# Two-layer attention plus mixture-of-experts block in raw Bass: a five-engine pipeline with a shared stage order, counted semaphores and a three-slot PSUM ring

A Trainium2 kernel in raw Bass, reviewed for correctness before it was run.

## The reference

~~~python
import numpy as np
import jax
import jax.numpy as jnp
def _softmax(x, axis=-1):
    return jax.nn.softmax(x, axis=axis)
def _gelu(x):
    return jax.nn.gelu(x, approximate=True)
def _silu(x):
    return jax.nn.silu(x)
def _sigmoid(x):
    return jax.nn.sigmoid(x)
def _layernorm(x, axis=-1, eps=1e-05):
    m = jnp.mean(x, axis=axis, keepdims=True)
    v = jnp.var(x, axis=axis, keepdims=True)
    return (x - m) / jnp.sqrt(v + eps)
def _scatter_add(tgt, idx, src, axis=0):
    return tgt.at[idx].add(src)
def _segment_sum(src, seg, n):
    return jax.ops.segment_sum(src, seg, n)
kernel_name = 'mk_prb_d2_jaxref_r8_e9495f'
def setup_inputs(seed: int=0):
    np.random.seed(seed)
    _w = jnp.asarray
    def _L0_attn_setup():
        import jax, jax.numpy as jnp
        import numpy as np
        D = 128
        H = 16
        HD = D // H
        EPS = 1e-06
        def _rmsnorm(x, w):
            xf = x.astype(jnp.float32)
            var = jnp.mean(xf * xf, axis=-1, keepdims=True)
            return (w * (xf * jax.lax.rsqrt(var + EPS))).astype(x.dtype)
        key = jax.random.key(seed)
        ks = jax.random.split(key, 10)
        B, N = (2, 256)
        s = 0.02
        return {'x': jax.random.normal(ks[0], (B, N, D), jnp.float32), 'Wq': jax.random.normal(ks[1], (D, D + H), jnp.float32) * s, 'bq': jnp.zeros((D + H,), jnp.float32), 'Wk': jax.random.normal(ks[2], (D, D), jnp.float32) * s, 'bk': jnp.zeros((D,), jnp.float32), 'Wv': jax.random.normal(ks[3], (D, D), jnp.float32) * s, 'bv': jnp.zeros((D,), jnp.float32), 'Wo': jax.random.normal(ks[4], (D, D), jnp.float32) * s, 'bo': jnp.zeros((D,), jnp.float32), 'qn_w': jnp.ones((HD,), jnp.float32), 'kn_w': jnp.ones((HD,), jnp.float32)}
    _L0_attn_in = _L0_attn_setup()
    def _L0_ffn_setup():
        import jax, jax.numpy as jnp
        import numpy as np
        B, S, D = (2, 256, 128)
        E, K, F = (16, 2, 64)
        FS = 128
        key = jax.random.key(seed)
        ks = jax.random.split(key, 8)
        def w(k, shape, fan_in):
            return jax.random.normal(k, shape, jnp.float32) / np.sqrt(fan_in).astype(np.float32)
        return {'x': jax.random.normal(ks[0], (B, S, D), jnp.float32), 'Wr': w(ks[1], (D, E), D), 'Wg': w(ks[2], (E, D, F), D), 'Wu': w(ks[3], (E, D, F), D), 'Wd': w(ks[4], (E, F, D), F), 'Sg': w(ks[5], (D, FS), D), 'Su': w(ks[6], (D, FS), D), 'Sd': w(ks[7], (FS, D), FS)}
    _L0_ffn_in = _L0_ffn_setup()
    def _L1_attn_setup():
        import jax, jax.numpy as jnp
        import numpy as np
        NUM_HEADS = 16
        key = jax.random.key(seed)
        kx, kq, kk, kv = jax.random.split(key, 4)
        N, S, D = (2, 512, 128)
        scale = 1.0 / np.sqrt(D)
        x = jax.random.normal(kx, (N, S, D), dtype=jnp.float32)
        Wq = jax.random.normal(kq, (D, D), dtype=jnp.float32) * scale
        Wk = jax.random.normal(kk, (D, D), dtype=jnp.float32) * scale
        Wv = jax.random.normal(kv, (D, D), dtype=jnp.float32) * scale
        return {'x': x, 'Wq': Wq, 'Wk': Wk, 'Wv': Wv}
    _L1_attn_in = _L1_attn_setup()
    def _L1_ffn_setup():
        import jax, jax.numpy as jnp
        import numpy as np
        E = 8
        TOPK = 2
        def _moe_forward(x, Wg, W1, W2, W3):
            B, S, D = x.shape
            xt = x.reshape(-1, D)
            T = xt.shape[0]
            logits = xt @ Wg.T
            scores = jax.nn.softmax(logits, axis=-1)
            w, idx = jax.lax.top_k(scores, TOPK)
            w = w / (w.sum(axis=-1, keepdims=True) + 1e-20)
            cw = jnp.zeros((T, E), xt.dtype).at[jnp.arange(T)[:, None], idx].add(w)
            h = jax.nn.silu(jnp.einsum('td,ehd->teh', xt, W1)) * jnp.einsum('td,ehd->teh', xt, W3)
            out = jnp.einsum('teh,edh->ted', h, W2)
            y = jnp.einsum('te,ted->td', cw, out)
            return y.reshape(B, S, D)
        key = jax.random.key(seed)
        k0, k1, k2, k3, k4 = jax.random.split(key, 5)
        B, S, D, H = (1, 256, 128, 352)
        scale = 0.02
        x = jax.random.normal(k0, (B, S, D), jnp.float32)
        Wg = jax.random.normal(k1, (E, D), jnp.float32) * scale
        W1 = jax.random.normal(k2, (E, H, D), jnp.float32) * scale
        W2 = jax.random.normal(k3, (E, D, H), jnp.float32) * scale
        W3 = jax.random.normal(k4, (E, H, D), jnp.float32) * scale
        return {'x': x, 'Wg': Wg, 'W1': W1, 'W2': W2, 'W3': W3}
    _L1_ffn_in = _L1_ffn_setup()
    _d = {'L0_attn_x': _L0_attn_in['x'], 'L0_attn_Wq': _L0_attn_in['Wq'], 'L0_attn_bq': _L0_attn_in['bq'], 'L0_attn_Wk': _L0_attn_in['Wk'], 'L0_attn_bk': _L0_attn_in['bk'], 'L0_attn_Wv': _L0_attn_in['Wv'], 'L0_attn_bv': _L0_attn_in['bv'], 'L0_attn_Wo': _L0_attn_in['Wo'], 'L0_attn_bo': _L0_attn_in['bo'], 'L0_attn_qn_w': _L0_attn_in['qn_w'], 'L0_attn_kn_w': _L0_attn_in['kn_w'], 'L0_ffn_Wr': _L0_ffn_in['Wr'], 'L0_ffn_Wg': _L0_ffn_in['Wg'], 'L0_ffn_Wu': _L0_ffn_in['Wu'], 'L0_ffn_Wd': _L0_ffn_in['Wd'], 'L0_ffn_Sg': _L0_ffn_in['Sg'], 'L0_ffn_Su': _L0_ffn_in['Su'], 'L0_ffn_Sd': _L0_ffn_in['Sd'], 'L1_attn_Wq': _L1_attn_in['Wq'], 'L1_attn_Wk': _L1_attn_in['Wk'], 'L1_attn_Wv': _L1_attn_in['Wv'], 'L1_ffn_Wg': _L1_ffn_in['Wg'], 'L1_ffn_W1': _L1_ffn_in['W1'], 'L1_ffn_W2': _L1_ffn_in['W2'], 'L1_ffn_W3': _L1_ffn_in['W3']}
    _x0 = _d['L0_attn_x']
    _d['L0_attn_x'] = jax.random.normal(jax.random.fold_in(jax.random.key(seed), 1), (4, 512, 128), dtype=_x0.dtype)
    del _x0
    return _d
def reference(L0_attn_x, L0_attn_Wq, L0_attn_bq, L0_attn_Wk, L0_attn_bk, L0_attn_Wv, L0_attn_bv, L0_attn_Wo, L0_attn_bo, L0_attn_qn_w, L0_attn_kn_w, L0_ffn_Wr, L0_ffn_Wg, L0_ffn_Wu, L0_ffn_Wd, L0_ffn_Sg, L0_ffn_Su, L0_ffn_Sd, L1_attn_Wq, L1_attn_Wk, L1_attn_Wv, L1_ffn_Wg, L1_ffn_W1, L1_ffn_W2, L1_ffn_W3):
    def _L0_attn_ref(x, Wq, bq, Wk, bk, Wv, bv, Wo, bo, qn_w, kn_w):
        import jax, jax.numpy as jnp
        import numpy as np
        D = 128
        H = 16
        HD = D // H
        EPS = 1e-06
        def _rmsnorm(x, w):
            xf = x.astype(jnp.float32)
            var = jnp.mean(xf * xf, axis=-1, keepdims=True)
            return (w * (xf * jax.lax.rsqrt(var + EPS))).astype(x.dtype)
        B, N, _ = x.shape
        qg = x @ Wq + bq
        Q, gate = (qg[..., :D], qg[..., D:])
        K = x @ Wk + bk
        V = x @ Wv + bv
        Q = Q.reshape(B, N, H, HD).transpose(0, 2, 1, 3)
        K = K.reshape(B, N, H, HD).transpose(0, 2, 1, 3)
        V = V.reshape(B, N, H, HD).transpose(0, 2, 1, 3)
        Q = _rmsnorm(Q, qn_w)
        K = _rmsnorm(K, kn_w)
        scores = jnp.einsum('bhqd,bhkd->bhqk', Q, K) / jnp.sqrt(jnp.float32(HD))
        attn = jax.nn.softmax(scores.astype(jnp.float32), axis=-1).astype(Q.dtype)
        out = jnp.einsum('bhqk,bhkd->bhqd', attn, V)
        out = out.transpose(0, 2, 1, 3)
        out = out * jax.nn.sigmoid(gate)[..., None]
        out = out.reshape(B, N, D)
        return out @ Wo + bo
    def _L0_ffn_ref(x, Wr, Wg, Wu, Wd, Sg, Su, Sd):
        import jax, jax.numpy as jnp
        import numpy as np
        B, S, D = (2, 256, 128)
        E, K, F = (16, 2, 64)
        FS = 128
        b, s, d = x.shape
        T = b * s
        xf = x.reshape(T, d)
        shared = jax.nn.silu(xf @ Sg) * (xf @ Su) @ Sd
        probs = jax.nn.softmax(xf @ Wr, axis=-1)
        topk_p, topk_i = jax.lax.top_k(probs, K)
        n_exp = Wr.shape[1]
        cw = jnp.zeros((T, n_exp), x.dtype).at[jnp.arange(T)[:, None], topk_i].add(topk_p)
        def step(acc, ew):
            wg, wu, wd, c = ew
            y = jax.nn.silu(xf @ wg) * (xf @ wu) @ wd
            return (acc + y * c[:, None], None)
        routed, _ = jax.lax.scan(step, jnp.zeros_like(xf), (Wg, Wu, Wd, cw.T))
        return (routed + shared).reshape(b, s, d)
    def _L1_attn_ref(x, Wq, Wk, Wv):
        import jax, jax.numpy as jnp
        import numpy as np
        NUM_HEADS = 16
        N, S, D = x.shape
        H = NUM_HEADS
        hd = D // H
        q = (x @ Wq.T).reshape(N, S, H, hd).transpose(0, 2, 1, 3)
        k = (x @ Wk.T).reshape(N, S, H, hd).transpose(0, 2, 1, 3)
        v = (x @ Wv.T).reshape(N, S, H, hd).transpose(0, 2, 1, 3)
        energy = jnp.einsum('nhqd,nhkd->nhqk', q, k)
        attn = jax.nn.softmax(energy / jnp.sqrt(jnp.float32(hd)), axis=3)
        out = jnp.einsum('nhql,nhld->nhqd', attn, v)
        return out.transpose(0, 2, 1, 3).reshape(N, S, D)
    def _L1_ffn_ref(x, Wg, W1, W2, W3):
        import jax, jax.numpy as jnp
        import numpy as np
        E = 8
        TOPK = 2
        def _moe_forward(x, Wg, W1, W2, W3):
            B, S, D = x.shape
            xt = x.reshape(-1, D)
            T = xt.shape[0]
            logits = xt @ Wg.T
            scores = jax.nn.softmax(logits, axis=-1)
            w, idx = jax.lax.top_k(scores, TOPK)
            w = w / (w.sum(axis=-1, keepdims=True) + 1e-20)
            cw = jnp.zeros((T, E), xt.dtype).at[jnp.arange(T)[:, None], idx].add(w)
            h = jax.nn.silu(jnp.einsum('td,ehd->teh', xt, W1)) * jnp.einsum('td,ehd->teh', xt, W3)
            out = jnp.einsum('teh,edh->ted', h, W2)
            y = jnp.einsum('te,ted->td', cw, out)
            return y.reshape(B, S, D)
        return _moe_forward(x, Wg, W1, W2, W3)
    x = L0_attn_x
    xn = _layernorm(x, axis=-1)
    x = x + _L0_attn_ref(xn, L0_attn_Wq, L0_attn_bq, L0_attn_Wk, L0_attn_bk, L0_attn_Wv, L0_attn_bv, L0_attn_Wo, L0_attn_bo, L0_attn_qn_w, L0_attn_kn_w) + _L0_ffn_ref(xn, L0_ffn_Wr, L0_ffn_Wg, L0_ffn_Wu, L0_ffn_Wd, L0_ffn_Sg, L0_ffn_Su, L0_ffn_Sd)
    xn = _layernorm(x, axis=-1)
    x = x + _L1_attn_ref(xn, L1_attn_Wq, L1_attn_Wk, L1_attn_Wv) + _L1_ffn_ref(xn, L1_ffn_Wg, L1_ffn_W1, L1_ffn_W2, L1_ffn_W3)
    return x
_drawn_inputs = setup_inputs
def setup_inputs(seed=0):
    import zlib
    import numpy as np
    out = dict(_drawn_inputs(seed))
    spreads = {'L0_attn_bq': (0.0, 0.8),
     'L0_attn_bk': (0.0, 0.8),
     'L0_attn_bv': (0.0, 0.653),
     'L0_attn_bo': (0.0, 0.1),
     'L0_attn_qn_w': (1.0, 0.6),
     'L0_attn_kn_w': (1.0, 0.6)}
    factors = {'L0_attn_Wq': 8.0,
     'L0_attn_Wk': 8.0,
     'L0_attn_Wv': 8.0,
     'L0_attn_Wo': 5.08,
     'L1_ffn_Wg': 8.0,
     'L1_ffn_W1': 8.0,
     'L1_ffn_W2': 8.0,
     'L1_ffn_W3': 8.0,
     'L1_attn_Wq': 2.84,
     'L1_attn_Wk': 2.796}
    for name, (base, spread) in spreads.items():
        noise = np.random.default_rng([zlib.crc32(name.encode()), seed]).standard_normal(out[name].shape)
        drawn = base * np.exp(spread * noise) if base else spread * noise
        out[name] = jnp.asarray(drawn.astype(out[name].dtype))
    for name, factor in factors.items():
        out[name] = (out[name] * factor).astype(out[name].dtype)
    return out
~~~

## The kernel

A first version; none has passed the check yet.

The kernel runs both transformer layers for four sequences, each layer as one block whose engines walk the same generated list of stages inside a loop over the batch. PSUM is a ring of three two-bank slots plus one bank for attention output and one for the feed-forward sum. Counted semaphores with starting credits express slot reuse and buffer depth. Scores are computed from three-way bf16 splits of Q and K stacked on the contraction axis, with the negated row maximum added as three more rows. The expert chunks are interleaved with the attention stages to keep TensorE busy.

~~~python
import concourse.bass as bass
from concourse import mybir
from contextlib import ExitStack
F32 = mybir.dt.float32
BF16 = mybir.dt.bfloat16
ACT = mybir.ActivationFunctionType
ALU = mybir.AluOpType
AXIS = mybir.AxisListType
B, N, D = 4, 512, 128
H, HD = 16, 8
P = 128
J = N // P
G, HG = 4, 4
VW = 32
STACK = 6 * HD
MAXROWS = 3
SLOTS = 3
BANK = 512
R = 3
LN_EPS = 1e-5
RMS_EPS = 1e-6
SCALE = float(HD) ** -0.5
NOT_THERE = -1.0
TAKEN = -2.0
class Tally:
    def __init__(self, nc, ctx, name, per, credit=0):
        self.sem = ctx.enter_context(nc.semaphore(name))
        self.per, self.credit = per, credit
    def at(self, i, k):
        return i * self.per + (self.credit + k)
def stages(layer):
    C = layer["chunks"]
    first_of = layer["expert_start"]
    out = [("LN",), ("XT",), ("QK",)]
    gu = []
    for c in range(C):
        one = []
        if layer["n"] == 1:
            if c == 0:
                one.append(("BC", 0))
            one.append(("GU", c))
            if c in first_of and first_of[c] + 1 < layer["E"]:
                one.append(("BC", first_of[c] + 1))
        else:
            one.append(("GU", c))
            if c >= 1:
                one.append(("BC", c - 1))
        if c >= 2:
            one.append(("DN", c - 2))
        gu.append(one)
    if layer["n"] == 0:
        out += [("SQ",), ("VG",), *gu[0], ("MS",)]
        done = 1
    else:
        out += [("VG",)]
        done = 0
    out += [("RT",), ("CW",)]
    lead = layer["lead"]
    for c in range(done, lead):
        out += gu[c]
    done = lead
    shares = layer["shares"]
    assert lead + sum(shares) == C, (lead, shares, C)
    for r in range(G + 2):
        mine = []
        if r < G:
            mine += [((u + 0.3) / 8, [("M", r, u)]) for u in range(8)]
        if 1 <= r <= G:
            g = r - 1
            mine += [(0.12, [("NT", g)])]
            for j in range(J):
                for half in range(2):
                    st = [("E", g, j, half)]
                    if half:
                        st.append(("PV", g, j))
                    mine.append((0.4 + 0.6 * (2 * j + half) / 8, st))
        if r >= 2:
            mine += [(0.05, [("AT", r - 2)])]
        for s in range(shares[r]):
            mine.append(((s + 0.1) / shares[r], gu[done]))
            done += 1
        mine.sort(key=lambda x: x[0])
        for _, st in mine:
            out += st
    out += [("DN", C - 2), ("DN", C - 1)]
    if layer["n"] == 0:
        out += [("OT",), ("OY",)]
    out += [("YT",), ("FIN",)]
    return out
FILLS = {"XT", "QK", "VG", "MS", "CW", "BC", "GU", "M", "NT", "E", "AT", "OT", "YT"}
def layer_block(nc, layer, x_all, hbm):
    n, E, C = layer["n"], layer["E"], layer["chunks"]
    VGW = layer["vgw"]
    order = stages(layer)
    ring = {}
    for stage in order:
        if stage[0] in FILLS:
            ring[stage] = len(ring)
    uses = [sum(1 for k in ring.values() if k % SLOTS == s) for s in range(SLOTS)]
    with ExitStack() as ctx:
        def sb(name, shape, dt=F32):
            return ctx.enter_context(nc.sbuf_tensor(f"{name}_{n}", shape, dt))
        w_att = sb("w_att", [P, layer["att_cols"]])
        w_gate = sb("w_gate", [P, layer["hidden"]])
        w_up = sb("w_up", [P, layer["hidden"]])
        w_down = sb("w_down", [P, C, D])
        wq, wk = w_att[:, 0:D], w_att[:, D:2 * D]
        wvg = w_att[:, 2 * D:2 * D + VGW]
        ident = sb("ident", [P, P])
        ident_b = sb("ident_b", [P, P], BF16)
        select = sb("select", [3 * E, 8 * P], BF16)
        select_f = sb("select_f", [3 * E, 8 * P])
        if n == 0:
            wo = w_att[:, 2 * D + VGW:3 * D + VGW]
            cols = sb("cols", [P, 6])
            bias_vg = sb("bias_vg", [P, D + H])
            head_mean = sb("head_mean", [P, P])
            squares = sb("squares", [P, 2, N])
            rinv = sb("rinv", [P, 2, N])
            qk_raw = sb("qk_raw", [P, 2, N])
            gate = sb("gate", [P, J, H])
            gate_sig = sb("gate_sig", [P, J, H])
            attT = sb("attT", [P, N])
            upc = sb("upc", [P, R, N])
            rest = squares
        else:
            rest = sb("rest", [P, 2, N])
            xe = sb("xe", [P, 2, N])
            out_sb = sb("out_sb", [P, J, D])
        stats = sb("stats", [P, J, 6])
        mv = sb("mv", [P, J, 2])
        rstd = sb("rstd", [P, J])
        var_eps = sb("var_eps", [P, J])
        minus_half = sb("minus_half", [P, 1])
        xn = sb("xn", [P, J, D])
        xnT = sb("xnT", [P, N])
        qk = sb("qk", [P, 2, N])
        parts = sb("parts", [P, 3, 2, N], BF16)
        q_stack = sb("q_stack", [STACK + MAXROWS, H, N], BF16)
        k_stack = sb("k_stack", [64, H, N], BF16)
        v = sb("v", [P, J, H, VW])
        logits = sb("logits", [P, J, E])
        lmax = sb("lmax", [P, J])
        probs = sb("probs", [P, J, E + 6])
        psum_ = sb("prob_sum", [P, J])
        top8 = sb("top8", [P, J, 8])
        top2 = sb("top2", [P, J, 8])
        marked = sb("marked", [P, J, E + 6])
        cw = sb("cw", [P, J, E])
        cw_rest = sb("cw_rest", [P, J, E])
        cw_parts = sb("cw_parts", [P, J, 3, E], BF16)
        cwT = sb("cwT", [3 * E, N], BF16)
        mx = sb("mx", [P, G, HG, J])
        mx_neg = sb("mx_neg", [P, J, HG])
        mx_rest = sb("mx_rest", [P, J, HG])
        mx_parts = sb("mx_parts", [P, G, J, 3, HG], BF16)
        mxT = sb("mxT", [3 * HG, G, N], BF16)
        probsT = sb("probsT", [P, J, HG, N])
        pv_sb = sb("pv_sb", [P, 2, N])
        inv = sb("inv", [P, J, HG])
        inv2 = sb("inv2", [P, J, HG])
        att = sb("att", [P, J, D])
        th = sb("th", [P, R, N])
        up = sb("up", [P, R, N])
        act = sb("act", [P, R, N])
        hid = sb("hid", [P, R, N])
        y_sb = sb("y_sb", [P, N])
        slot = [ctx.enter_context(nc.psum_tensor(f"slot{s}_{n}", [P, 2 * BANK], F32)) for s in range(SLOTS)]
        pv_ps = ctx.enter_context(nc.psum_tensor(f"pv_ps_{n}", [P, BANK], F32))
        y_ps = ctx.enter_context(nc.psum_tensor(f"y_ps_{n}", [P, BANK], F32))
        def tally(name, per, credit=0):
            return Tally(nc, ctx, f"{name}_{n}", per, credit)
        full = [tally(f"full{s}", uses[s]) for s in range(SLOTS)]
        free = [tally(f"free{s}", uses[s], 1) for s in range(SLOTS)]
        loaded = [ctx.enter_context(nc.semaphore(f"loaded{k}_{n}")) for k in range(4)]
        consts_set = ctx.enter_context(nc.semaphore(f"consts_set_{n}"))
        sel_set = ctx.enter_context(nc.semaphore(f"sel_set_{n}"))
        ln_done = tally("ln_done", 1)
        var_done = tally("var_done", 1)
        rstd_done = tally("rstd_done", 1)
        qkraw_done = tally("qkraw_done", 1)
        sq_done = tally("sq_done", 1)
        qk_done = tally("qk_done", 2)
        hi_done = tally("hi_done", 1)
        parts_done = tally("parts_done", 1)
        parts_out = tally("parts_out", 16, 16)
        stack_in = tally("stack_in", 12 * 16)
        v_done = tally("v_done", J)
        logits_done = tally("logits_done", 1)
        gate_raw = tally("gate_raw", 1)
        gate_tanh = tally("gate_tanh", 1)
        exp_routed = tally("exp_routed", 1)
        cw_done = tally("cw_done", 1)
        cwp_done = tally("cwp_done", 1)
        actgu = tally("actgu", 2 * C)
        h_done = tally("h_done", C, R)
        h_used = tally("h_used", C, R)
        mxp_done = tally("mxp_done", G)
        mx_out = [tally(f"mx_out{g}", 16) for g in range(G)]
        mx_in = [tally(f"mx_in{g}", 16) for g in range(G)]
        p_used = tally("p_used", G * J, J)
        pv_full = tally("pv_full", G)
        pv_out = tally("pv_out", G, 1)
        y_full = tally("y_full", 1)
        y_out = tally("y_out", 1, 1)
        out_done = tally("out_done", 1)
        out_dma = tally("out_dma", 16, 16)
        dve_chain = tally("dve_chain", layer["dve_chain"])
        pool_chain = tally("pool_chain", layer["pool_chain"])
        def chunk_rows(c):
            return 96 if n == 1 and c % 3 == 2 else P
        def chunk_col(c):
            return (c // 3) * 352 + (c % 3) * P if n == 1 else c * P
        def s_of(stage):
            return ring[stage] % SLOTS
        def wait_full(eng, i, stage):
            eng.wait_ge(full[s_of(stage)].sem, full[s_of(stage)].at(i, ring[stage] // SLOTS + 1))
        def wait_free(eng, i, stage):
            eng.wait_ge(free[s_of(stage)].sem, free[s_of(stage)].at(i, ring[stage] // SLOTS))
        def wait_emptied(eng, i, stage):
            eng.wait_ge(free[s_of(stage)].sem, free[s_of(stage)].at(i, ring[stage] // SLOTS + 1))
        def wait(eng, t, i, k):
            eng.wait_ge(t.sem, t.at(i, k))
        block = ctx.enter_context(nc.Block())
        @block.sync
        def _(sp):
            if n == 0:
                sp.dma_start(x_all[:], hbm["x"].rearrange("(t p) d -> p t d", p=P)).then_inc(loaded[0], 16)
                sp.dma_start(ident[:], hbm["ident"]).then_inc(loaded[0], 16)
                sp.dma_start(cols[:], hbm["cols"]).then_inc(loaded[0], 16)
                sp.dma_start(bias_vg[:], hbm["bias_vg"].partition_broadcast(P)).then_inc(loaded[0], 16)
                sp.dma_start(head_mean[:], hbm["head_mean"]).then_inc(loaded[0], 16)
            else:
                sp.dma_start(ident[:], hbm["ident"]).then_inc(loaded[0], 16)
            sp.dma_start(w_att[:], hbm["att"]).then_inc(loaded[0], 16)
            sp.dma_start(select_f[:], hbm["select"]).then_inc(loaded[1], 16)
            sp.dma_start(w_gate[:], hbm["gate"]).then_inc(loaded[2], 16)
            sp.dma_start(w_up[:], hbm["up"]).then_inc(loaded[2], 16)
            if n == 0:
                sp.dma_start(w_down[:], hbm["down"]).then_inc(loaded[3], 16)
            else:
                for part in range(3):
                    rows = min(P, 352 - part * P)
                    sp.dma_start(w_down[0:rows, part:C:3, :],
                                 hbm["down"][:, part * P:part * P + rows, :].rearrange("e f d -> f e d"))\
                      .then_inc(loaded[3], 16)
            sp.wait_ge(consts_set, 5)
            with sp.Fori(0, B, 1) as i:
                for stage in order:
                    kind = stage[0]
                    if kind == "RT":
                        wait(sp, parts_done, i, 1)
                        sp.dma_start(hbm["parts"][i].rearrange("k a p t -> p (k a) t"),
                                     parts[:].rearrange("p k a t -> p (k a) t")).then_inc(parts_out.sem, 16)
                        wait(sp, parts_out, i, 16)
                        wait(sp, p_used, i, 0)
                        for r, part in enumerate((0, 0, 0, 1, 1, 2)):
                            sp.dma_start(q_stack[r * HD:(r + 1) * HD, :, :],
                                         hbm["parts"][i, part, 0].rearrange("(d h) t -> d h t", h=H))\
                              .then_inc(stack_in.sem, 16)
                        for r, part in enumerate((0, 1, 2, 0, 1, 0)):
                            sp.dma_start(k_stack[r * HD:(r + 1) * HD, :, :],
                                         hbm["parts"][i, part, 1].rearrange("(d h) t -> d h t", h=H))\
                              .then_inc(stack_in.sem, 16)
                    elif kind == "NT":
                        g = stage[1]
                        wait_emptied(sp, i, stage)
                        sp.dma_start(hbm["maxima"][i, g], mxT[:, g, :]).then_inc(mx_out[g].sem, 16)
                        wait(sp, mx_out[g], i, 16)
                        sp.dma_start(q_stack[STACK:STACK + MAXROWS, g * HG:(g + 1) * HG, :],
                                     hbm["maxima"][i, g].rearrange("(a h) t -> a h t", h=HG))\
                          .then_inc(mx_in[g].sem, 16)
                    elif kind == "FIN" and n == 1:
                        wait(sp, out_done, i, 1)
                        sp.dma_start(hbm["out"][i].rearrange("(t p) d -> p t d", p=P), out_sb[:])\
                          .then_inc(out_dma.sem, 16)
            if n == 1:
                sp.wait_ge(out_dma.sem, out_dma.at(B - 1, 16))
        @block.tensor
        def _(pe):
            pe.wait_ge(loaded[0], 96 if n == 0 else 32)
            pe.wait_ge(consts_set, 5)
            pe.wait_ge(sel_set, 2)
            waited_weights = [False]
            pe.wait_ge(loaded[2], 32)
            pe.wait_ge(loaded[3], 16 if n == 0 else 48)
            with pe.Fori(0, B, 1) as i:
                for stage in order:
                    kind = stage[0]
                    if stage in ring:
                        ps = slot[s_of(stage)]
                        filled = full[s_of(stage)].sem
                        wait_free(pe, i, stage)
                    if kind == "XT":
                        wait(pe, ln_done, i, 1)
                        for j in range(J):
                            last = nc.tensor.transpose(ps[:, j * P:(j + 1) * P], xn[:, j, :], ident[:])
                        last.then_inc(filled, 1)
                    elif kind == "QK":
                        wait_emptied(pe, i, ("XT",))
                        nc.tensor.matmul(ps[:, 0:N], wq, xnT[:], start=True, stop=True)
                        nc.tensor.matmul(ps[:, BANK:BANK + N], wk, xnT[:], start=True, stop=True)\
                            .then_inc(filled, 1)
                    elif kind == "VG":
                        for j in range(J):
                            c0 = (j // 2) * BANK + (j % 2) * VGW
                            last = nc.tensor.matmul(ps[:, c0:c0 + VGW], xnT[:, j * P:(j + 1) * P], wvg,
                                                    start=True, stop=True)
                        last.then_inc(filled, 1)
                    elif kind == "MS":
                        wait(pe, sq_done, i, 1)
                        for a in range(2):
                            last = nc.tensor.matmul(ps[:, a * BANK:a * BANK + N], head_mean[:], squares[:, a, :],
                                                    start=True, stop=True)
                        last.then_inc(filled, 1)
                    elif kind == "CW":
                        wait(pe, cwp_done, i, 1)
                        psb = ps[:, 0:BANK].bitcast(BF16)
                        for j in range(J):
                            last = nc.tensor.transpose(psb[0:3 * E, j * P:(j + 1) * P],
                                                       cw_parts[:, j].rearrange("p a e -> p (a e)"), ident_b[:])
                        last.then_inc(filled, 1)
                    elif kind == "BC":
                        e = stage[1]
                        if e == 0:
                            wait_emptied(pe, i, ("CW",))
                        nc.tensor.matmul(ps[:, 0:N], select[:, e * P:(e + 1) * P], cwT[:],
                                         start=True, stop=True).then_inc(filled, 1)
                    elif kind == "GU":
                        c = stage[1]
                        rows, c0 = chunk_rows(c), chunk_col(c)
                        moving = xnT[:]
                        if n == 1:
                            wait_emptied(pe, i, ("BC", c // 3))
                            moving = xe[:, (c // 3) % 2, :]
                        nc.tensor.matmul(ps[0:rows, 0:N], w_gate[:, c0:c0 + rows], xnT[:], start=True, stop=True)
                        nc.tensor.matmul(ps[0:rows, BANK:BANK + N], w_up[:, c0:c0 + rows], moving,
                                         start=True, stop=True).then_inc(filled, 1)
                    elif kind == "DN":
                        c = stage[1]
                        rows = chunk_rows(c)
                        if c == 0:
                            wait(pe, y_out, i, 0)
                        wait(pe, h_done, i, c + 1)
                        last = nc.tensor.matmul(y_ps[:, 0:N], w_down[0:rows, c, :], hid[0:rows, c % R, :],
                                                start=(c == 0), stop=(c == C - 1 and n == 1))
                        last.then_inc(h_used.sem, 1)
                    elif kind == "M":
                        g, u = stage[1], stage[2]
                        if (g, u) == (0, 0):
                            wait(pe, stack_in, i, 12 * 16)
                        h, j0 = g * HG + u // 2, 2 * (u % 2)
                        for a in range(2):
                            last = nc.tensor.matmul(ps[:, a * BANK:a * BANK + N],
                                                    q_stack[0:STACK, h, (j0 + a) * P:(j0 + a + 1) * P],
                                                    k_stack[0:STACK, h, :], start=True, stop=True)
                        last.then_inc(filled, 1)
                    elif kind == "NT":
                        g = stage[1]
                        wait(pe, mxp_done, i, g + 1)
                        psb = ps[:, 0:BANK].bitcast(BF16)
                        for j in range(J):
                            last = nc.tensor.transpose(psb[0:3 * HG, j * P:(j + 1) * P],
                                                       mx_parts[:, g, j].rearrange("p a h -> p (a h)"), ident_b[:])
                        last.then_inc(filled, 1)
                    elif kind == "E":
                        g, j, half = stage[1:]
                        if j == 0 and half == 0:
                            wait(pe, mx_in[g], i, 16)
                        for a in range(2):
                            h = g * HG + 2 * half + a
                            last = nc.tensor.matmul(ps[:, a * BANK:a * BANK + N],
                                                    k_stack[0:STACK + MAXROWS, h, j * P:(j + 1) * P],
                                                    q_stack[:, h, :], start=True, stop=True)
                        last.then_inc(filled, 1)
                    elif kind == "PV":
                        g, j = stage[1:]
                        if (g, j) == (0, 0):
                            wait(pe, v_done, i, J)
                        if j == 0:
                            wait(pe, pv_out, i, g)
                        wait_emptied(pe, i, ("E", g, j, 0))
                        wait_emptied(pe, i, ("E", g, j, 1))
                        for a in range(HG):
                            last = nc.tensor.matmul(pv_ps[a * VW:(a + 1) * VW, 0:N], v[:, j, g * HG + a, :],
                                                    probsT[:, j, a, :], start=(j == 0), stop=(j == J - 1),
                                                    skip_group_check=True)
                        last.then_inc(p_used.sem, 1)
                    elif kind == "AT":
                        g = stage[1]
                        wait(pe, pv_out, i, g + 1 - 0)
                        for j in range(J):
                            last = nc.tensor.transpose(ps[:, j * P:(j + 1) * P],
                                                       pv_sb[:, g % 2, j * P:(j + 1) * P], ident[:])
                        last.then_inc(filled, 1)
                    elif kind == "OT":
                        wait_emptied(pe, i, ("AT", G - 1))
                        for j in range(J):
                            last = nc.tensor.transpose(ps[:, j * P:(j + 1) * P], att[:, j, :], ident[:])
                        last.then_inc(filled, 1)
                    elif kind == "OY":
                        wait_emptied(pe, i, ("OT",))
                        nc.tensor.matmul(y_ps[:, 0:N], wo, attT[:], start=False, stop=True).then_inc(y_full.sem, 1)
                    elif kind == "YT":
                        wait(pe, y_out, i, 1)
                        for j in range(J):
                            last = nc.tensor.transpose(ps[:, j * P:(j + 1) * P], y_sb[:, j * P:(j + 1) * P], ident[:])
                        last.then_inc(filled, 1)
        @block.scalar
        def _(sc):
            if n == 0:
                sc.wait_ge(loaded[0], 96)
            with sc.Fori(0, B, 1) as i:
                for stage in order:
                    kind = stage[0]
                    if stage in ring:
                        ps = slot[s_of(stage)]
                        freed = free[s_of(stage)].sem
                    if kind == "XT":
                        wait_full(sc, i, stage)
                        nc.scalar.activation(xnT[:], ps[:, 0:N], ACT.Copy).then_inc(freed, 1)
                    elif kind == "QK":
                        wait_full(sc, i, stage)
                        if n == 0:
                            nc.scalar.activation(qk_raw[:, 0, :], ps[:, 0:N], ACT.Identity,
                                                 bias=cols[:, 0:1]).then_inc(qkraw_done.sem, 1)
                            nc.scalar.activation(qk_raw[:, 1, :], ps[:, BANK:BANK + N], ACT.Identity,
                                                 bias=cols[:, 1:2]).then_inc(freed, 1)
                        else:
                            nc.scalar.activation(qk[:], ps[:].rearrange("p (a t) -> p a t", a=2), ACT.Copy)\
                                .then_inc(freed, 1)
                            wait_emptied(sc, i, stage)
                            wait(sc, parts_out, i, 0)
                            nc.scalar.activation(parts[:, 0], qk[:], ACT.Copy).then_inc(hi_done.sem, 1)
                    elif kind == "MS" and n == 0:
                        wait_full(sc, i, stage)
                        nc.scalar.activation(rinv[:].rearrange("p a t -> p (a t)"), ps[:], ACT.Sqrt, bias=cols[:, 5:6])\
                            .then_inc(freed, 1)
                        wait(sc, qk_done, i, 2)
                        wait(sc, parts_out, i, 0)
                        nc.scalar.activation(parts[:, 0], qk[:], ACT.Copy).then_inc(hi_done.sem, 1)
                    elif kind == "RT":
                        if n == 0:
                            wait(sc, gate_raw, i, 1)
                            nc.scalar.activation(gate_sig[:], gate[:], ACT.Tanh, scale=0.5)\
                                .then_inc(gate_tanh.sem, 1)
                        wait(sc, logits_done, i, 1)
                        nc.scalar.activation(probs[:, :, 0:E], logits[:], ACT.Exp).then_inc(exp_routed.sem, 1)
                    elif kind == "CW":
                        wait_full(sc, i, stage)
                        nc.scalar.activation(cwT[:], ps[:, 0:BANK].bitcast(BF16)[0:3 * E, 0:N], ACT.Copy)\
                            .then_inc(freed, 1)
                    elif kind == "GU":
                        c = stage[1]
                        rows = chunk_rows(c)
                        wait_full(sc, i, stage)
                        wait(sc, h_done, i, c + 1 - R)
                        nc.scalar.activation(up[0:rows, c % R, :], ps[0:rows, BANK:BANK + N], ACT.Copy, scale=0.5)\
                            .then_inc(actgu.sem, 1)
                        nc.scalar.activation(th[0:rows, c % R, :], ps[0:rows, 0:N], ACT.Tanh, scale=0.5)\
                            .then_inc(actgu.sem, 1)
                    elif kind == "NT":
                        g = stage[1]
                        wait_full(sc, i, stage)
                        nc.scalar.activation(mxT[:, g, :], ps[:, 0:BANK].bitcast(BF16)[0:3 * HG, 0:N], ACT.Copy)\
                            .then_inc(freed, 1)
                    elif kind == "E":
                        g, j, half = stage[1:]
                        wait_full(sc, i, stage)
                        if half == 0:
                            wait(sc, p_used, i, g * J + j + 1 - J)
                        nc.scalar.activation(probsT[:, j, 2 * half:2 * half + 2, :],
                                             ps[:].rearrange("p (a t) -> p a t", a=2), ACT.Exp, scale=SCALE)\
                            .then_inc(freed, 1)
                        if j == J - 1 and half == 1:
                            sc.wait_ge(p_used.sem, p_used.at(i, (g + 1) * J))
                            nc.scalar.activation(pv_sb[:, g % 2, :], pv_ps[:], ACT.Copy).then_inc(pv_out.sem, 1)
                    elif kind == "OT":
                        wait_full(sc, i, stage)
                        nc.scalar.activation(attT[:], ps[:, 0:N], ACT.Copy).then_inc(freed, 1)
                    elif kind == "YT":
                        if n == 0:
                            wait(sc, y_full, i, 1)
                            nc.scalar.activation(y_sb[:], y_ps[:], ACT.Identity, bias=cols[:, 4:5])\
                                .then_inc(y_out.sem, 1)
                        else:
                            wait(sc, h_used, i, C)
                            nc.scalar.activation(y_sb[:], y_ps[:], ACT.Copy).then_inc(y_out.sem, 1)
        @block.vector
        def _(ve):
            used = [0]
            def link(i, ins):
                used[0] += 1
                ins.then_inc(dve_chain.sem, 1)
                wait(ve, dve_chain, i, used[0])
            nc.vector.memset(minus_half[:], -0.5).then_inc(consts_set, 1)
            nc.vector.memset(v[:], 1.0).then_inc(consts_set, 1)
            nc.vector.memset(k_stack[32:64], 1.0).then_inc(consts_set, 1)
            nc.vector.memset(probs[:], NOT_THERE).then_inc(consts_set, 1)
            nc.vector.memset(top2[:], NOT_THERE).then_inc(consts_set, 1)
            ve.wait_ge(loaded[0], 96 if n == 0 else 32)
            nc.vector.tensor_copy(ident_b[:], ident[:]).then_inc(sel_set, 1)
            ve.wait_ge(loaded[1], 16)
            nc.vector.tensor_copy(select[:], select_f[:]).then_inc(sel_set, 1)
            ve.wait_ge(consts_set, 5)
            with ve.Fori(0, B, 1) as i:
                for stage in order:
                    kind = stage[0]
                    if stage in ring:
                        ps = slot[s_of(stage)]
                        freed = free[s_of(stage)].sem
                    if kind == "LN":
                        for j in range(J):
                            last = nc.vector.bn_stats(stats[:, j, :], x_all[:, bass.ds(i * J + j, 1), :].rearrange("p a d -> p (a d)"))
                        link(i, last)
                        for j in range(J):
                            last = nc.vector.bn_aggr(mv[:, j, :], stats[:, j, :])
                        link(i, last)
                        nc.vector.tensor_scalar(var_eps[:], mv[:, :, 1], LN_EPS, None, ALU.add).then_inc(var_done.sem, 1)
                        wait(ve, rstd_done, i, 1)
                        for j in range(J):
                            last = nc.vector.tensor_scalar(xn[:, j, :], x_all[:, bass.ds(i * J + j, 1), :].rearrange("p a d -> p (a d)"),
                                                           mv[:, j, 0:1], rstd[:, j:j + 1], ALU.subtract, ALU.mult)
                        last.then_inc(ln_done.sem, 1)
                    elif kind == "VG":
                        wait_full(ve, i, stage)
                        wait(ve, p_used, i, 0)
                        for j in range(J):
                            c0 = (j // 2) * BANK + (j % 2) * VGW
                            pv = ps[:, c0:c0 + D].rearrange("p (h d) -> p h d", h=H)
                            if n == 0:
                                ins = nc.vector.tensor_tensor(v[:, j, :, 0:HD], pv,
                                                              bias_vg[:, 0:D].rearrange("p (h d) -> p h d", h=H), ALU.add)
                            else:
                                ins = nc.vector.tensor_copy(v[:, j, :, 0:HD], pv)
                            ins.then_inc(v_done.sem, 1)
                        both = ps[:].rearrange("p (a t) -> p a t", a=2)[:, :, 0:2 * VGW].rearrange("p a (b w) -> p a b w", b=2)
                        lg4 = logits[:].rearrange("p (a b) e -> p a b e", a=2)
                        if n == 0:
                            bg = bias_vg[:, D:D + H].unsqueeze(1).unsqueeze(1).broadcast_to([P, 2, 2, H])
                            nc.vector.tensor_tensor(gate[:].rearrange("p (a b) e -> p a b e", a=2), both[:, :, :, D:D + H],
                                                    bg, ALU.add).then_inc(gate_raw.sem, 1)
                            wait(ve, gate_raw, i, 1)
                        nc.vector.tensor_copy(lg4, both[:, :, :, VGW - E:VGW]).then_inc(freed, 1)
                        wait_emptied(ve, i, stage)
                    elif kind == "MS":
                        wait_emptied(ve, i, stage)
                        link(i, nc.vector.reciprocal(rinv[:], rinv[:]))
                        for a in range(2):
                            nc.vector.scalar_tensor_tensor(out=qk[:, a, :], in0=qk_raw[:, a, :], scalar=cols[:, 2 + a:3 + a],
                                                           in1=rinv[:, a, :], op0=ALU.mult, op1=ALU.mult)\
                                .then_inc(qk_done.sem, 1)
                    elif kind == "RT":
                        link(i, nc.vector.tensor_reduce(lmax[:], logits[:], AXIS.X, ALU.max))
                        nc.vector.tensor_tensor(logits[:], logits[:], lmax[:].unsqueeze(2).broadcast_to([P, J, E]),
                                                ALU.subtract).then_inc(logits_done.sem, 1)
                        p = probs[:, :, 0:E]
                        wait(ve, exp_routed, i, 1)
                        link(i, nc.vector.tensor_reduce(psum_[:], p, AXIS.X, ALU.add))
                        link(i, nc.vector.reciprocal(psum_[:], psum_[:]))
                        link(i, nc.vector.tensor_tensor(p, p, psum_[:].unsqueeze(2).broadcast_to([P, J, E]), ALU.mult))
                        for j in range(J):
                            last = nc.vector.max(top8[:, j, :], probs[:, j, 0:E])
                        link(i, last)
                        link(i, nc.vector.tensor_copy(top2[:, :, 0:2], top8[:, :, 0:2]))
                        for j in range(J):
                            last = nc.vector.match_replace(marked[:, j, :], top2[:, j, :], probs[:, j, :], TAKEN)
                        link(i, last)
                        c_in = nc.vector.scalar_tensor_tensor(out=cw[:], in0=marked[:, :, 0:E], scalar=(NOT_THERE + TAKEN) / 2,
                                                              in1=p, op0=ALU.is_lt, op1=ALU.mult)
                        if n == 0:
                            c_in.then_inc(cw_done.sem, 1)
                            wait(ve, gate_tanh, i, 1)
                            link(i, nc.vector.tensor_scalar(gate_sig[:], gate_sig[:], 1.0, 0.5, ALU.add, ALU.mult))
                        else:
                            link(i, c_in)
                            link(i, nc.vector.tensor_tensor(psum_[:], top8[:, :, 0], top8[:, :, 1], ALU.add))
                            link(i, nc.vector.tensor_scalar(psum_[:], psum_[:], 1e-20, None, ALU.add))
                            link(i, nc.vector.reciprocal(psum_[:], psum_[:]))
                            nc.vector.tensor_tensor(cw[:], cw[:], psum_[:].unsqueeze(2).broadcast_to([P, J, E]), ALU.mult)\
                                .then_inc(cw_done.sem, 1)
                    elif kind == "BC":
                        e = stage[1]
                        wait_full(ve, i, stage)
                        if n == 1:
                            nc.vector.tensor_tensor(xe[:, e % 2, :], xnT[:], ps[:, 0:N], ALU.mult).then_inc(freed, 1)
                        else:
                            c = e + 1
                            wait(ve, h_done, i, c + 1 - R)
                            nc.vector.tensor_tensor(upc[:, c % R, :], up[:, c % R, :], ps[:, 0:N], ALU.mult)\
                                .then_inc(freed, 1)
                    elif kind == "GU":
                        c = stage[1]
                        rows = chunk_rows(c)
                        wait(ve, actgu, i, 2 * (c + 1))
                        wait(ve, h_done, i, c + 1 - R)
                        wait_full(ve, i, stage)
                        nc.vector.scalar_tensor_tensor(out=act[0:rows, c % R, :], in0=th[0:rows, c % R, :], scalar=1.0,
                                                       in1=ps[0:rows, 0:N], op0=ALU.add, op1=ALU.mult)\
                            .then_inc(freed, 1)
                    elif kind == "M":
                        g, u = stage[1], stage[2]
                        hh, j0 = u // 2, 2 * (u % 2)
                        wait_full(ve, i, stage)
                        nc.vector.tensor_reduce(mx[:, g, hh, j0:j0 + 2], ps[:].rearrange("p (a t) -> p a t", a=2),
                                                AXIS.X, ALU.max).then_inc(freed, 1)
                    elif kind == "AT":
                        g = stage[1]
                        wait_full(ve, i, stage)
                        src = ps[:, 0:N].rearrange("p (j h c) -> p j h c", j=J, h=HG)
                        link(i, nc.vector.reciprocal(inv[:], src[:, :, :, HD]))
                        use = inv
                        if n == 0:
                            link(i, nc.vector.tensor_tensor(inv2[:], inv[:], gate_sig[:, :, g * HG:(g + 1) * HG], ALU.mult))
                            use = inv2
                        dst = att[:, :, g * HG * HD:(g + 1) * HG * HD].rearrange("p j (h d) -> p j h d", h=HG)
                        nc.vector.tensor_tensor(dst, src[:, :, :, 0:HD], use[:].unsqueeze(3).broadcast_to([P, J, HG, HD]),
                                                ALU.mult).then_inc(freed, 1)
                    elif kind == "YT":
                        wait_full(ve, i, stage)
                        xs = x_all[:, bass.ds(i * J, J), :]
                        y = ps[:, 0:N].rearrange("p (j d) -> p j d", j=J)
                        if n == 0:
                            nc.vector.tensor_tensor(xs, xs, y, ALU.add).then_inc(freed, 1)
                        else:
                            wait(ve, out_dma, i, 0)
                            nc.vector.tensor_tensor(out_sb[:], xs, y, ALU.add).then_inc(freed, 1)
                            wait_emptied(ve, i, stage)
                            nc.vector.tensor_tensor(out_sb[:], out_sb[:], att[:], ALU.add).then_inc(out_done.sem, 1)
            assert used[0] == dve_chain.per, (n, "dve", used)
        @block.gpsimd
        def _(gp):
            used = [0]
            def link(i, ins):
                used[0] += 1
                ins.then_inc(pool_chain.sem, 1)
                wait(gp, pool_chain, i, used[0])
            for t in (*free, parts_out, h_done, h_used, p_used, pv_out, y_out, out_dma):
                gp.sem_inc(t.sem, t.credit)
            gp.wait_ge(consts_set, 5)
            with gp.Fori(0, B, 1) as i:
                for stage in order:
                    kind = stage[0]
                    if kind == "LN":
                        wait(gp, var_done, i, 1)
                        nc.gpsimd.tensor_tensor(rstd[:], var_eps[:], minus_half[:].broadcast_to([P, J]), ALU.pow)\
                            .then_inc(rstd_done.sem, 1)
                    elif kind == "SQ":
                        wait(gp, qkraw_done, i, 1)
                        wait_emptied(gp, i, ("QK",))
                        nc.gpsimd.tensor_tensor(squares[:], qk_raw[:], qk_raw[:], ALU.mult).then_inc(sq_done.sem, 1)
                    elif kind == ("MS" if n == 0 else "QK"):
                        if n == 0:
                            wait(gp, qk_done, i, 2)
                        else:
                            wait_emptied(gp, i, stage)
                        wait(gp, hi_done, i, 1)
                        link(i, nc.gpsimd.tensor_tensor(rest[:], qk[:], parts[:, 0], ALU.subtract))
                        link(i, nc.gpsimd.tensor_tensor(parts[:, 1], qk[:], parts[:, 0], ALU.subtract))
                        nc.gpsimd.tensor_tensor(parts[:, 2], rest[:], parts[:, 1], ALU.subtract)\
                            .then_inc(parts_done.sem, 1)
                    elif kind == "RT":
                        wait(gp, cw_done, i, 1)
                        link(i, nc.gpsimd.tensor_copy(cw_parts[:, :, 0, :], cw[:]))
                        link(i, nc.gpsimd.tensor_tensor(cw_rest[:], cw[:], cw_parts[:, :, 0, :], ALU.subtract))
                        link(i, nc.gpsimd.tensor_copy(cw_parts[:, :, 1, :], cw_rest[:]))
                        nc.gpsimd.tensor_tensor(cw_parts[:, :, 2, :], cw_rest[:], cw_parts[:, :, 1, :], ALU.subtract)\
                            .then_inc(cwp_done.sem, 1)
                    elif kind == "GU":
                        c = stage[1]
                        rows = chunk_rows(c)
                        if n == 1 or c == 0:
                            wait_emptied(gp, i, ("GU", c))
                            wait(gp, h_used, i, c + 1 - R)
                            nc.gpsimd.tensor_tensor(hid[0:rows, c % R, :], act[0:rows, c % R, :], up[0:rows, c % R, :],
                                                    ALU.mult).then_inc(h_done.sem, 1)
                    elif kind == "BC" and n == 0:
                        c = stage[1] + 1
                        wait_emptied(gp, i, ("GU", c))
                        wait_emptied(gp, i, stage)
                        wait(gp, h_used, i, c + 1 - R)
                        nc.gpsimd.tensor_tensor(hid[:, c % R, :], act[:, c % R, :], upc[:, c % R, :],
                                                ALU.mult).then_inc(h_done.sem, 1)
                    elif kind == "M" and stage[2] == 7:
                        g = stage[1]
                        for u in range(8):
                            if all(s_of(("M", g, w)) != s_of(("M", g, u)) for w in range(u + 1, 8)):
                                wait_emptied(gp, i, ("M", g, u))
                        hi, mid, lo = (mx_parts[:, g, :, a, :] for a in range(3))
                        link(i, nc.gpsimd.tensor_scalar(mx_neg[:], mx[:, g].rearrange("p h j -> p j h"), -1.0, None, ALU.mult))
                        link(i, nc.gpsimd.tensor_copy(hi, mx_neg[:]))
                        link(i, nc.gpsimd.tensor_tensor(mx_rest[:], mx_neg[:], hi, ALU.subtract))
                        link(i, nc.gpsimd.tensor_copy(mid, mx_rest[:]))
                        nc.gpsimd.tensor_tensor(lo, mx_rest[:], mid, ALU.subtract).then_inc(mxp_done.sem, 1)
            assert used[0] == pool_chain.per, (n, "pool", used)
def layers():
    return (
        {"n": 0, "E": 16, "chunks": 9, "hidden": 9 * P, "vgw": D + H + 16, "att_cols": 2 * D + (D + H + 16) + D,
         "expert_start": {}, "lead": 2, "shares": (2, 1, 1, 1, 2, 0), "dve_chain": 19, "pool_chain": 21},
        {"n": 1, "E": 8, "chunks": 24, "hidden": 8 * 352, "vgw": D + 8, "att_cols": 2 * D + (D + 8),
         "expert_start": {3 * e: e for e in range(8)}, "lead": 3, "shares": (6, 4, 4, 3, 3, 1), "dve_chain": 17,
         "pool_chain": 21},
    )
def two_layers(nc, h0, h1):
    with ExitStack() as ctx:
        x_all = ctx.enter_context(nc.sbuf_tensor("x_all", [P, B * J, D], F32))
        l0, l1 = layers()
        layer_block(nc, l0, x_all, h0)
        layer_block(nc, l1, x_all, h1)
def kernel(**inputs):
    import numpy as np
    import concourse.bacc as bacc
    from concourse.bass_utils import run_bass_kernel_spmd
    x = {k: np.asarray(a) for k, a in inputs.items()}
    by_d = np.arange(D).reshape(H, HD).T.reshape(D)
    per_d = np.repeat(np.arange(HD), H)
    f0, f1 = x["L0_ffn_Wg"], x["L1_ffn_W1"]
    def side(a):
        return np.transpose(a, (1, 0, 2)).reshape(D, -1)
    wq0 = x["L0_attn_Wq"]
    eye = np.eye(P, dtype=np.float32)
    sel0 = np.zeros((3, 16, 8, P), np.float32)
    sel1 = np.zeros((3, 8, 8, P), np.float32)
    for c in range(8):
        sel0[:, 2 * c, c, 0:64] = 1.0
        sel0[:, 2 * c + 1, c, 64:128] = 1.0
        sel1[:, c, c, :] = 1.0
    head_mean = (np.arange(P)[:, None] % H == np.arange(P)[None] % H).astype(np.float32) / HD
    arrays0 = {
        "x": x["L0_attn_x"].reshape(B * N, D),
        "ident": eye,
        "select": sel0.reshape(48, 8 * P),
        "head_mean": head_mean,
        "cols": np.stack([x["L0_attn_bq"][:D][by_d], x["L0_attn_bk"][by_d], x["L0_attn_qn_w"][per_d],
                          x["L0_attn_kn_w"][per_d], x["L0_attn_bo"], np.full(D, RMS_EPS, np.float32)], axis=1),
        "bias_vg": np.concatenate([x["L0_attn_bv"], x["L0_attn_bq"][D:]]),
        "att": np.concatenate([wq0[:, :D][:, by_d], x["L0_attn_Wk"][:, by_d], x["L0_attn_Wv"], wq0[:, D:],
                               x["L0_ffn_Wr"], x["L0_attn_Wo"]], axis=1),
        "gate": np.concatenate([x["L0_ffn_Sg"], side(x["L0_ffn_Wg"])], axis=1),
        "up": np.concatenate([x["L0_ffn_Su"], side(x["L0_ffn_Wu"])], axis=1),
        "down": np.concatenate([x["L0_ffn_Sd"][None], x["L0_ffn_Wd"].reshape(8, P, D)]).transpose(1, 0, 2),
    }
    arrays1 = {
        "ident": eye,
        "select": sel1.reshape(24, 8 * P),
        "att": np.concatenate([x["L1_attn_Wq"].T[:, by_d], x["L1_attn_Wk"].T[:, by_d], x["L1_attn_Wv"].T,
                               x["L1_ffn_Wg"].T], axis=1),
        "gate": side(np.transpose(x["L1_ffn_W1"], (0, 2, 1))),
        "up": side(np.transpose(x["L1_ffn_W3"], (0, 2, 1))),
        "down": np.transpose(x["L1_ffn_W2"], (0, 2, 1)),
    }
    nc = bacc.Bacc("TRN2", target_bir_lowering=False, num_devices=1)
    given, hbm = {}, []
    for n, arrays in enumerate((arrays0, arrays1)):
        aps = {}
        for name, a in arrays.items():
            a = np.ascontiguousarray(a)
            full = f"in{n}_{name}"
            given[full] = a
            aps[name] = nc.dram_tensor(full, a.shape, mybir.dt.from_np(a.dtype), kind="ExternalInput").ap()
        aps["parts"] = nc.dram_tensor(f"parts{n}", (B, 3, 2, P, N), BF16, kind="Internal").ap()
        aps["maxima"] = nc.dram_tensor(f"maxima{n}", (B, G, 3 * HG, N), BF16, kind="Internal").ap()
        hbm.append(aps)
    hbm[1]["out"] = nc.dram_tensor("out", (B, N, D), F32, kind="ExternalOutput").ap()
    two_layers(nc, hbm[0], hbm[1])
    r = run_bass_kernel_spmd(nc, [given], core_ids=[0])
    return r.results[0]["out"]
~~~

## The check

The check is the build for the chip, then a run in the instruction-level simulator with its race detector on. The run must end, and the outputs must be finite and agree with the reference within bounds. The ways it can end:

A. it passes
B. a data race: two accesses to the same memory (SBUF, PSUM or DRAM) that nothing orders, a PSUM bank conflict among them
C. a semaphore race: a wait that different increments can meet, or an increment or clear that is not ordered with a wait and can change what the wait sees
D. deadlock or hang: instructions wait on each other for ever, whether the build finds the cycle, the simulator stops, or the run times out
E. NaN or inf turns up in an output or on the way
F. wrong values: finite, but they differ from the reference by more than the check allows
G. a read of memory that was never written or still holds another tile's data, or an access out of bounds
H. the build refuses the kernel: no space, an operand or instruction that the hardware rules do not allow, or a check of the builder such as low-precision accumulation
I. the chip stops the program with an error

## The review, before the run

**PSUM ring.** Three slots of two banks, plus `pv_ps` and `y_ps`, use exactly eight banks. Every kind in `FILLS` has one `then_inc(filled, 1)` and one `then_inc(freed, 1)`. XT, QK, MS, CW, NT, E and OT are freed by ScalarE; VG, BC, GU, M, AT and YT by VectorE. Layer 0 has 96 fills (32 per slot). Layer 1 has 109, and `uses` counts each slot separately, so `i * per` stays right across trips. In GU both engines read the slot, but VectorE first waits `actgu` at `2 * (c + 1)`, so there is no bank conflict.

**Credits.** `gp.sem_inc(t.sem, t.credit)` precedes every dependent increment. PE's first `p_used` increment follows an E stage in which ScalarE waited for `p_used >= 1`, so the credit of 4 is already in. `parts_out`, `pv_out`, `y_out` and `h_used` close the same way.

**Chunk buffers, depth 3.** `wait(sc, h_done, i, c + 1 - R)` gives `i*C + c + 1`, which means chunk c-3 is finished. C is 9 or 24, both multiples of 3, so `c % R` lines up across trips. `hid` is guarded by `h_used`, whose DN(c-3) sits in `gu[c-1]`, earlier in the order.

**Attention buffers.**
- `probsT[:, j]` waits for PV(g-1, j): `16i + 4g + j + 1`, correct.
- `pv_sb[:, g % 2]` has no direct wait, but E(g) is filled after AT(g-2) in PE order.
- `q_stack` and `k_stack` are reloaded after `wait(sp, p_used, i, 0)`, when all 16 PVs of the previous trip are done.
- The DRAM round trips wait on `parts_out` and `mx_out` before reading back.
- `stack_in` counts 12 × 16 and is waited for in full.
- `k_stack` rows 48–50 keep the 1.0 from the memset of 32:64, and the DMAs wait for `consts_set`.

**Same-engine dependences.** VectorE links number 2+1+8+8 = 19 in layer 0 and 2+11+4 = 17 in layer 1. GpSimd has 2+3+16 = 21 in both. All match the asserts. In layer 1 the VectorE read of `att` in YT follows AT(3) through GU 23, `h_done`, DN 23, `y_out` and the YT fill.

**Aliasing.** In layer 0 `rest = squares`. GpSimd overwrites it only after `qk_done`, which follows MS on PE. `xe` alternates over eight experts; BC(e+1) is issued after the last GU of expert e-1.

**Deadlock.** All engines walk one `order`, and each wait but one, which names the next stage, names an earlier stage, an earlier trip or a satisfiable step of the same stage. The tightest is ScalarE at E(g,3,1) waiting for PV(g,3), which PE issues next and which needs only the exponentials already done.

**Shapes and memory.** SBUF is about 185 KB per partition in each layer, against roughly 208 KiB usable. `att_cols` is 544 and 392. The last chunk of each layer-1 expert uses 96 rows everywhere. `by_d`, `head_mean`, `select` and the `down` layouts agree with the reference. The `v` columns beyond 8 are 1.0, so column `HD` is the softmax denominator. The six -1 pads in `probs` absorb the six -1 entries of `top2`.

**Numerics.** Six bf16 products keep nearly fp32 accuracy, and the maximum is split exactly. Silu and sigmoid through tanh are right, as is the top-2 renormalisation in layer 1 only.

**Accumulation.** The four PV groups share a bank but lie in separate 32-partition quadrants. The Trainium skill's PSUM page says a first matmul clears written bits only for the bank and quadrants it writes, so they do not disturb each other. `y_ps` starts at DN 0 and is closed by OY or the last DN.

**Least trust.** Builder acceptance: `pv_ps[a * VW:(a + 1) * VW, 0:N]` reaches start partition 96 with no explicit tile position. The skill's TensorE page allows 96. The stepped slice `part:C:3`, `ALU.pow` on GpSimd and register-valued waits are similar unknowns. Any reuse of semaphores between the two blocks would rest on their being cleared. No line shows a fault.

A 0.64, B 0.09, C 0.05, D 0.04, E 0.02, F 0.05, G 0.02, H 0.08, I 0.01

Forecast: A

## The result

The version passed the check.

## Why

The run shows a pass for the whole program. No earlier try and no run with a part left out is shown, so the reasons below come from reading the code. Every "would have" is not run.

**PSUM ring.** PE fills a slot only after `wait_free`, which for use k of a slot asks for `i * per + 1 + k`: the credit plus every earlier release. `uses` counts each slot separately. That matters in layer 1, where 109 fills do not divide by three. One common `per` would have let the targets drift from the second trip on.

**Two readers of a GU slot.** ScalarE reads both banks, and VectorE then reads the first. `wait(ve, actgu, i, 2 * (c + 1))` puts VectorE after both ScalarE reads, and only VectorE releases the slot. A target one lower would have left the second ScalarE read, which is of that same bank, unordered with VectorE's.

**Expert buffers.** `h_done` and `h_used` start with credit 3, so `c + 1 - R` resolves to `i*C + c + 1`: chunk c-3 is finished. C is 9 or 24, so `c % R` continues unbroken from trip to trip. With a C that 3 does not divide, the same count would not always have named the last user of that buffer.

**Attention output.** At E(g,3,1) ScalarE's exponential carries `.then_inc(freed, 1)` ahead of the wait on `p_used`. PE can therefore pass both `wait_emptied` lines and issue PV(g,3). Placing that wait before the exponential would have made the two engines wait for each other.

**DRAM round trips.** SP waits for `parts_out` before reading `parts` back, and for `mx_out[g]` before reading `maxima` back. Each trip uses its own `hbm["parts"][i]`. `stack_in` is shared by twelve DMAs, but PE waits for all 192 counts of the trip, so a partial count decides nothing.

**Several groups in one bank.** The four PV groups lie in separate 32-partition quadrants. VG puts two groups with `start=True` into each bank, on the same quadrants. This is safe because each is one complete matmul: clearing the written bits does not erase data, and neither group adds again. Splitting VG's contraction into two interleaved accumulating matmuls would have lost partial sums.

**Numbers.** The six products 00, 01, 02, 10, 11, 20 give the scores. The shift by the maximum need not equal the largest score bit for bit, because column `HD` of `v` is 1.0. The denominator is therefore summed from the same `probsT` as the numerator, and the shift cancels. The six pads of `probs` take the six `NOT_THERE` entries of `top2`, which leaves exactly two experts marked. Both expert weightings use linearity: layer 1 scales the input of the up projection, and layer 0 scales its output.

**What is open.** The pass does not say which waits are needed and which are implied by others. It gives neither the margin to the error bound nor the time taken. The text printed does not show whether the two blocks share semaphores, or how those would be cleared between them; the pass shows only that it works here.

## On a chip

The simulator pass does not settle the accuracy of the activation functions on silicon: the Trainium skill's page "ScalarE: Activation LUTs" describes Exp, Tanh and Sqrt as table approximations with error budgets per function, and this kernel uses all three. Nothing shown compares simulator values with a chip for this kernel, and no chip run is shown.

## The review in hindsight

The forecast was right. The deciding step was to replace trust in the stage list by arithmetic. It resolved the credited waits into absolute counts ("`i*C + c + 1`, which means chunk c-3 is finished"), counted 96 and 109 fills, and matched the link totals 19, 17 and 21 to the asserts. It also took up a buffer without a direct wait, `pv_sb`, and found the order through PE: AT(g-2) comes before E(g).

Its least trusted place was acceptance by the builder, such as an output starting at partition 96. The pass closes that doubt for this build.

One gap is real. The accumulation paragraph treats PV and `y_ps` but passes over VG, which opens two `start=True` groups in the same quadrants of one bank. That case rests on a different reason from PV's: each group is a single matmul. The review also leaves out why small differences between the M and E scores are harmless, namely that the denominator comes from the same exponentials. Neither gap changes the answer.

## What to carry to other kernels

In a hand-synchronised kernel with credited semaphores, turn every wait into an absolute count for a general trip, and check that the buffer depth divides the number of uses per trip or that the indexing allows for it. For a buffer with no wait of its own, look for the order through another engine's stage sequence before calling it safe or unsafe. When several matmul groups share a PSUM bank, ask whether they lie in separate quadrants or are each one complete matmul; a group that adds again after another group's `start=True` matmul in the same quadrant of that bank is safe on neither ground.
